# A change to a kernel

A Trainium2 kernel in raw Bass. Each change is traced through the code before it is run; then its result is given, and at the end why.

## The inputs

From the reference program:

~~~python
kernel_name = 'mk_recurrent_d1_jaxref_r8_b9789c'
_drawn_inputs = setup_inputs
def setup_inputs(seed: int=0):
    np.random.seed(seed)
    _w = jnp.asarray
    def _L0_attn_setup():
        import jax, jax.numpy as jnp
        import numpy as np
        import math
        B, T, D_IN, D_OUT = (2, 256, 512, 512)
        N_HEADS, N_KV = (32, 8)
        HEAD_DIM = D_OUT // N_HEADS
        GROUP_SIZE = N_HEADS // N_KV
        ROPE_BASE = 500000.0
        CTX = 256
        def _rope_tables(head_dim, base, seq_len):
            inv_freq = 1.0 / base ** (jnp.arange(0, head_dim, 2, dtype=jnp.float32) / head_dim)
            t = jnp.arange(seq_len, dtype=jnp.float32)
            freqs = jnp.einsum('i,j->ij', t, inv_freq)
            return (jnp.cos(freqs), jnp.sin(freqs))
        def _apply_rope(x, cos, sin):
            x1, x2 = jnp.split(x, 2, axis=-1)
            c = cos[None, None]
            s = sin[None, None]
            return jnp.concatenate([x1 * c - x2 * s, x1 * s + x2 * c], axis=-1)
        key = jax.random.key(seed)
        ks = jax.random.split(key, 5)
        scale = 0.02
        return {'x': jax.random.normal(ks[0], (B, T, D_IN), dtype=jnp.float32), 'Wq': jax.random.normal(ks[1], (D_IN, D_OUT), dtype=jnp.float32) * scale, 'Wk': jax.random.normal(ks[2], (D_IN, N_KV * HEAD_DIM), dtype=jnp.float32) * scale, 'Wv': jax.random.normal(ks[3], (D_IN, N_KV * HEAD_DIM), dtype=jnp.float32) * scale, 'Wo': jax.random.normal(ks[4], (D_OUT, D_OUT), dtype=jnp.float32) * scale}
    _L0_attn_in = _L0_attn_setup()
    def _L0_ffn_setup():
        import jax, jax.numpy as jnp
        import numpy as np
        GROUP_SIZE = 128
        THRESHOLD = 0.5
        EPS = 1e-08
        def ternary_quantize_groupwise(w):
            out_f, in_f = w.shape
            num_groups = in_f // GROUP_SIZE
            g = w.reshape(out_f, num_groups, GROUP_SIZE)
            scale = jnp.maximum(jnp.mean(jnp.abs(g), axis=-1, keepdims=True), EPS)
            w_norm = g / scale
            q = jnp.where(w_norm > THRESHOLD, 1.0, jnp.where(w_norm < -THRESHOLD, -1.0, 0.0))
            return (q * scale).reshape(out_f, in_f)
        key = jax.random.key(seed)
        k1, k2 = jax.random.split(key)
        x = jax.random.normal(k1, (2, 256, 512), dtype=jnp.float32)
        weight = jax.random.normal(k2, (512, 512), dtype=jnp.float32)
        return {'x': x, 'weight': weight}
    _L0_ffn_in = _L0_ffn_setup()
    _d = {'L0_attn_x': _L0_attn_in['x'], 'L0_attn_Wq': _L0_attn_in['Wq'], 'L0_attn_Wk': _L0_attn_in['Wk'], 'L0_attn_Wv': _L0_attn_in['Wv'], 'L0_attn_Wo': _L0_attn_in['Wo'], 'L0_ffn_weight': _L0_ffn_in['weight']}
    _x0 = _d['L0_attn_x']
    _d['L0_attn_x'] = jax.random.normal(jax.random.fold_in(jax.random.key(seed), 1), (1, 1024, 512), dtype=_x0.dtype)
    del _x0
    return _d
def setup_inputs(seed=0):
    import zlib
    import numpy as np
    out = dict(_drawn_inputs(seed))
    spreads = {}
    factors = {}
    for name, (base, spread) in spreads.items():
        noise = np.random.default_rng([zlib.crc32(name.encode()), seed]).standard_normal(out[name].shape)
        drawn = base * np.exp(spread * noise) if base else spread * noise
        out[name] = jnp.asarray(drawn.astype(out[name].dtype))
    for name, factor in factors.items():
        out[name] = (out[name] * factor).astype(out[name].dtype)
    return out
~~~

## The kernel

This version passes the check below.

~~~python
from contextlib import ExitStack
import numpy as np
import concourse.bass as bass
from concourse import mybir
F32 = mybir.dt.float32
BF16 = mybir.dt.bfloat16
ALU = mybir.AluOpType
ACT = mybir.ActivationFunctionType
AX = mybir.AxisListType
P = 128
D = 512
DC = D // P
T = 1024
NT = T // P
NH = 32
NG = 8
HG = NH // NG
HD = D // NH
HALF = HD // 2
QK = D + NG * HD
QKV = QK + NG * HD
QKH = NH + NG
NPROD = 6
KS = NPROD * HD
KM = KS + 3
QUANT = 128
NQ = D // QUANT
THRESHOLD = 0.5
SCALE_EPS = 1e-8
LN_EPS = 1e-5
SM_SCALE = 1.0 / float(np.sqrt(HD))
LOWEST = -3.0e38
ROPE_BASE = 500000.0
UNITS = NT * (NT + 1) // 2
SPAN = 512 // P
Q_SLOT = (0, 0, 0, 1, 1, 2)
K_SLOT = (0, 1, 2, 0, 1, 0)
TURN_BANKS = (0, 5)
PROJ_BANKS = (1, 3)
STACK_BANKS = (6, 7)
SCORE_BANKS = (0, 1, 2)
MAX_BANKS = (3, 4)
ACC_BANKS = (5, 6)
ROW_BANK = 7
MERGE_BANK = 3
OUT_BANKS = (4, 7)
PROBS = 4
def first_unit(s):
    return s * (s + 1) // 2
def max_chunks(s):
    return [(half, j) for half in range(s // SPAN + 1) for j in range(HG)]
def chunks_before(s):
    return sum(len(max_chunks(r)) for r in range(s))
CHUNKS = chunks_before(NT)
def attention_steps():
    lead = 14.0
    steps = []
    cost = {}
    for s in range(NT):
        for half, j in max_chunks(s):
            width = min(s + 1 - half * SPAN, SPAN) * P
            cost[s, half, j] = width / 0.96 + 70
    whole, at = sum(cost.values()), 0.0
    for (s, half, j), c in cost.items():
        steps.append((at / whole * UNITS - lead, "max", (s, half, j)))
        at += c
        if (half, j) == max_chunks(s)[-1]:
            steps.append((at / whole * UNITS - lead, "split", (s,)))
            steps.append((at / whole * UNITS - lead + 3.05, "row", (s,)))
    lag = 2.5
    for s in range(NT):
        for kt in range(s + 1):
            u = first_unit(s) + kt
            steps.append((u, "score", (s, kt)))
            steps.append((u + lag, "value", (s, kt)))
        steps.append((u + lag + 0.1, "drain", (s,)))
        steps.append((u + lag + 1.6, "turn", (s,)))
    first = first_unit(NT - 1)
    steps.append((first + SPAN - 1 + lag + 0.2 - UNITS, "load", (0,)))
    steps.append((UNITS - 1 + lag + 0.2 - UNITS, "load", (1,)))
    return sorted(steps, key=lambda x: x[0])
STEPS = attention_steps()
def steps_within(start, stop, spans):
    found = [(time + UNITS * dg, dg, kind, args) for dg in spans for time, kind, args in STEPS
             if start <= time + UNITS * dg < stop]
    return [x[1:] for x in sorted(found, key=lambda x: x[0])]
PROLOGUE = steps_within(-UNITS, 0, (0,))
FIRST_BODY = steps_within(0, UNITS, (0, 1))
BODY = steps_within(0, UNITS, (-1, 0, 1))
LAST_BODY = steps_within(0, UNITS, (-1, 0))
EPILOGUE = steps_within(UNITS, 2 * UNITS, (0,))
def attention(eng, steps):
    def walk(plan, g):
        for dg, kind, args in plan:
            if kind in steps:
                steps[kind](g + dg, *args)
    walk(FIRST_BODY, 0)
    with eng.Fori(1, NG - 1) as g:
        walk(BODY, g)
    walk(LAST_BODY, NG - 1)
    walk(EPILOGUE, NG - 1)
def prologue(steps, linear=None):
    for i, (_, kind, args) in enumerate(PROLOGUE):
        for n in range(DC):
            if linear and i == len(PROLOGUE) * n // DC:
                linear(NT - DC + n)
        if kind in steps:
            steps[kind](0, *args)
def wait(eng, sem, value):
    if not isinstance(value, int) or value > 0:
        eng.wait_ge(sem, value)
def pass_waits(eng, sem):
    eng.sem_inc(sem, 1)
def build(nc, x, wq, wk, wv, wo, weight, rope_cos, rope_sin, out):
    with ExitStack() as ctx:
        def sb(name, shape, dt=F32):
            return ctx.enter_context(nc.sbuf_tensor(name, shape, dt))
        def sem(name):
            return ctx.enter_context(nc.semaphore(name))
        x_sb = sb("x_sb", [P, NT, D])
        xn = sb("xn", [P, 2, D])
        xnT = sb("xnT", [P, DC, T])
        w_qkv = sb("w_qkv", [P, DC, QKV])
        w_lin = sb("w_lin", [P, DC, D])
        w_linT = sb("w_linT", [P, DC, D])
        w_out = w_linT
        cos_sb = sb("cos_sb", [P, NT, HD])
        sin_sb = sb("sin_sb", [P, NT, HD])
        gate = sb("gate", [P, NT, D])
        qst = sb("qst", [KM, NG * NT * HG * P], BF16)
        kst = sb("kst", [KM, NG * T], BF16)
        v_all = sb("v_all", [P, NG * NT * HD])
        v_grp = sb("v_grp", [P, NT, 2 * HD])
        ident = sb("ident", [P, P])
        ident_b = sb("ident_b", [P, P], BF16)
        causal = sb("causal", [P, SPAN * P])
        stats = sb("stats", [P, NT, 6])
        mean_var = sb("mean_var", [P, NT, 2])
        var_eps = sb("var_eps", [P, NT])
        std = sb("std", [P, NT])
        rstd = sb("rstd", [P, NT])
        q_sum = sb("q_sum", [P, DC * NQ])
        q_scale = sb("q_scale", [P, DC * NQ])
        q_above = sb("q_above", [P, DC * NQ])
        q_below = sb("q_below", [P, DC * NQ])
        w_pos = sb("w_pos", [P, D])
        w_neg = sb("w_neg", [P, D])
        rope_a = sb("rope_a", [P, QK])
        rope_b = sb("rope_b", [P, QK])
        roped = sb("roped", [P, QK])
        rest = sb("rest", [P, QK])
        parts = sb("parts", [P, 2, QKH, NPROD, HD], BF16)
        z_exp = sb("z_exp", [P, D])
        z_den = sb("z_den", [P, D])
        top = sb("top", [P, 2, 2, HG])
        top_rest = sb("top_rest", [P, 2, HG])
        top_parts = sb("top_parts", [P, 2, HG, 3], BF16)
        seen = xn
        probs = w_lin
        drained = sb("drained", [P, 2, P])
        rden = sb("rden", [P, 2, HG])
        attn = xnT[:, :, :].rearrange("p c t -> p (c t)")
        attnT = w_qkv[:, 0:2, 0:D]
        gated = w_qkv[:, 2:4, 0:D]
        bank = ctx.enter_context(nc.psum_tensor("bank", [P, 8, 512], F32))
        banks_flat = bank[:, :, :].rearrange("p b n -> p (b n)")
        x_in = [sem(f"x_in{t}") for t in range(NT)]
        wqkv_in, wout_in, wlin_in, rope_in, out_done = map(sem, ("wqkv_in", "wout_in", "wlin_in", "rope_in", "out_done"))
        zeroed, ident_ready, causal_ready, ones_ready = map(sem, ("zeroed", "ident_ready", "causal_ready", "ones_ready"))
        stats_done, mean_done, eps_done, std_done, rstd_done, xn_done = map(
            sem, ("stats_done", "mean_done", "eps_done", "std_done", "rstd_done", "xn_done"))
        quant_step, signs_done, quant_done = map(sem, ("quant_step", "signs_done", "quant_done"))
        turned, turn_copied, qkv_done = map(sem, ("turned", "turn_copied", "qkv_done"))
        rope_done, roped_done, high_done, rest_done, mid_done, low_done = map(
            sem, ("rope_done", "roped_done", "high_done", "rest_done", "mid_done", "low_done"))
        stacked, stack_out_a, stack_out_v = map(sem, ("stacked", "stack_out_a", "stack_out_v"))
        z_done, zexp_done, zden_done, zrec_done, gate_done = map(
            sem, ("z_done", "zexp_done", "zden_done", "zrec_done", "gate_done"))
        max_scored, max_taken, split_step, row_turned, row_placed = map(
            sem, ("max_scored", "max_taken", "split_step", "row_turned", "row_placed"))
        v_loaded, scored, exp_done, masked, valued, acc_drained, acc_turned, rden_done, divided = map(
            sem, ("v_loaded", "scored", "exp_done", "masked", "valued", "acc_drained", "acc_turned", "rden_done", "divided"))
        pool_passed, dve_passed = sem("pool_passed"), sem("dve_passed")
        merged, merge_copied, projected, gated_done, summed = map(
            sem, ("merged", "merge_copied", "projected", "gated_done", "summed"))
        def q_rows(p0, p1, g, s, j=0, n=HG):
            return qst[p0:p1, bass.ds(g * (NT * HG * P) + (s * HG + j) * P, n * P)]
        def k_rows(p1, g, kt, n=1):
            return kst[0:p1, bass.ds(g * T + kt * P, n * P)]
        def tile_no(g, s):
            return g * NT + s
        def unit_no(g, s, kt):
            return g * UNITS + first_unit(s) + kt
        def chunk_no(g, s, half, j):
            return g * CHUNKS + chunks_before(s) + half * HG + j
        def heads(ap):
            return ap.rearrange("p (h d) -> p h d", d=HD)
        def z_bank(t):
            return TURN_BANKS[t % 2]
        def stack_src(n, b):
            flat = bank[0:KS, STACK_BANKS[n % 2], :].bitcast(BF16)
            return flat.rearrange("p (g n) -> p g n", g=2 if b < NH // 8 else NG)
        def stack_dst(t, b):
            if b < NH // 8:
                return qst[0:KS, :].rearrange("p (g t n) -> p g t n", g=NG, t=NT)[:, 2 * b:2 * b + 2, t, :]
            return kst[0:KS, :].rearrange("p (g t n) -> p g t n", g=NG, t=NT)[:, :, t, :]
        block = ctx.enter_context(nc.Block())
        @block.sync
        def _(sp):
            x_rows = x.rearrange("a (t p) d -> p (a t) d", p=P)
            for t in range(2):
                sp.dma_start(x_sb[:, t, :], x_rows[:, t, :]).then_inc(x_in[t], 16)
            sp.dma_start(w_qkv[:, :, 0:D], wq.rearrange("(c p) n -> p c n", p=P)).then_inc(wqkv_in, 16)
            sp.dma_start(w_lin[:, :, :], weight.rearrange("(c p) n -> p c n", p=P)).then_inc(wlin_in, 16)
            for t in range(2, NT):
                sp.dma_start(x_sb[:, t, :], x_rows[:, t, :]).then_inc(x_in[t], 16)
            sp.wait_ge(z_done, NT)
            sp.dma_start(w_out[:, :, :], wo.rearrange("(c p) n -> p c n", p=P)).then_inc(wout_in, 16)
            out_rows = out.rearrange("a (t p) d -> p (a t) d", p=P)
            for t in range(NT):
                sp.wait_ge(summed, t + 1)
                sp.dma_start(out_rows[:, t, :], x_sb[:, t, :]).then_inc(out_done, 16)
            sp.wait_ge(out_done, 16 * NT)
        @block.gpsimd
        def _(pool):
            pool.memset(v_grp[:, :, HD:2 * HD], 1.0).then_inc(ones_ready, 1)
            for m in (ident, ident_b, causal):
                pool.memset(m[:, :], 0.0).then_inc(zeroed, 1)
            pool.wait_ge(zeroed, 3)
            for m in (ident, ident_b):
                pool.affine_select(out=m[:, :], in_=m[:, :], compare_op=ALU.not_equal, fill=1.0, base=0,
                                   pattern=[[-1, P]], channel_multiplier=1).then_inc(ident_ready, 1)
            last_tile = causal[:, (SPAN - 1) * P:SPAN * P]
            pool.affine_select(out=last_tile, in_=last_tile, compare_op=ALU.is_ge, fill=LOWEST, base=0,
                               pattern=[[-1, P]], channel_multiplier=1).then_inc(causal_ready, 1)
            pool.wait_ge(causal_ready, 1)
            pool.memset(kst[KS:KM, :], 1.0).then_inc(ones_ready, 1)
            pool.wait_ge(ones_ready, 2)
            def quantise(c):
                pool.wait_ge(signs_done, c + 1)
                pool.tensor_tensor(w_lin[:, c, :], w_pos[:, :], w_neg[:, :], ALU.subtract).then_inc(quant_done, 1)
            quantise(0)
            for t in range(NT):
                pool.wait_ge(rope_done, t + 1)
                if t >= 1:
                    pool.wait_ge(high_done, t)
                pool.tensor_tensor(roped[:, :], rope_a[:, :], rope_b[:, :], ALU.add).then_inc(roped_done, 1)
                if t + 1 < DC:
                    quantise(t + 1)
                pool.wait_ge(mid_done, t + 1)
                stk = parts[:, t % 2]
                pool.tensor_tensor(stk[:, 0:NH, 5, :], heads(rest[:, 0:D]), stk[:, 0:NH, 3, :], ALU.subtract)
                pool.tensor_tensor(stk[:, NH:QKH, 2, :], heads(rest[:, D:QK]), stk[:, NH:QKH, 1, :],
                                   ALU.subtract).then_inc(low_done, 1)
            def split(g, s):
                n = tile_no(g, s)
                pool.wait_ge(max_taken, chunk_no(g, s, *max_chunks(s)[-1]) + 1)
                wait(pool, row_turned, n - 1)
                pass_waits(pool, pool_passed)
                t0, t1 = top[:, s % 2, s // SPAN, :], top_rest[:, s % 2, :]
                part = [top_parts[:, s % 2, :, i] for i in range(3)]
                pool.tensor_scalar(part[0], t0, -1.0, None, ALU.mult).then_inc(split_step, 1)
                pool.wait_ge(split_step, n * 5 + 1)
                pool.tensor_tensor(t1, t0, part[0], ALU.add).then_inc(split_step, 1)
                pool.wait_ge(split_step, n * 5 + 2)
                pass_waits(pool, pool_passed)
                pool.tensor_scalar(part[1], t1, -1.0, None, ALU.mult).then_inc(split_step, 1)
                pool.wait_ge(split_step, n * 5 + 3)
                pool.tensor_tensor(t1, t1, part[1], ALU.add).then_inc(split_step, 1)
                pool.wait_ge(split_step, n * 5 + 4)
                pass_waits(pool, pool_passed)
                pool.tensor_scalar(part[2], t1, -1.0, None, ALU.mult).then_inc(split_step, 1)
            def load(g, half):
                before = first_unit(NT - 1) + SPAN if half == 0 else UNITS
                wait(pool, valued, (g - 1) * UNITS + before)
                n = SPAN * HD
                pool.tensor_copy(v_grp[:, half * SPAN:(half + 1) * SPAN, 0:HD],
                                 heads(v_all[:, bass.ds(g * (2 * n) + half * n, n)])).then_inc(v_loaded, 1)
            def mask(g, s, kt):
                if kt < s:
                    return
                u = unit_no(g, s, kt)
                pool.wait_ge(exp_done, u + 1)
                pass_waits(pool, pool_passed)
                p = probs[:, (first_unit(s) + kt) % PROBS, :].rearrange("p (h q) -> p h q", h=HG)
                pool.affine_select(out=p, in_=p, compare_op=ALU.is_ge, fill=0.0, base=0,
                                   pattern=[[0, HG], [1, P]], channel_multiplier=-1).then_inc(masked, 1)
            steps = {"split": split, "load": load, "score": mask}
            pool.wait_ge(rope_done, NT)
            prologue(steps)
            attention(pool, steps)
        @block.scalar
        def _(act):
            for w, lo, hi in ((wk, D, QK), (wv, QK, QKV)):
                act.dma_start(w_qkv[:, :, lo:hi], w.rearrange("(c p) n -> p c n", p=P)).then_inc(wqkv_in, 16)
            for sbuf, dram in ((cos_sb, rope_cos), (sin_sb, rope_sin)):
                act.dma_start(sbuf[:, :, :], dram).then_inc(rope_in, 16)
            def deviation(t):
                act.wait_ge(eps_done, t + 1)
                act.activation(std[:, t:t + 1], var_eps[:, t:t + 1], ACT.Sqrt).then_inc(std_done, 1)
            turn_count = 0
            def turn_out(dst):
                nonlocal turn_count
                act.wait_ge(turned, turn_count + 1)
                src = bank[:, TURN_BANKS[turn_count % 2], :].rearrange("p (c n) -> p c n", c=DC)
                act.activation(dst, src, ACT.Copy).then_inc(turn_copied, 1)
                turn_count += 1
            def x_out(t):
                turn_out(xnT[:, :, t * P:(t + 1) * P])
            def high(t):
                act.wait_ge(roped_done, t + 1)
                if t >= 2:
                    act.wait_ge(stacked, QKH // 8 * (t - 1))
                stk = parts[:, t % 2]
                q, k = heads(roped[:, 0:D]).unsqueeze(2), heads(roped[:, D:QK]).unsqueeze(2)
                act.activation(stk[:, 0:NH, 0:3, :], q.broadcast_to([P, NH, 3, HD]), ACT.Copy)
                act.activation(stk[:, NH:QKH, 0:4:3, :], k.broadcast_to([P, NG, 2, HD]), ACT.Copy)
                act.activation(stk[:, NH:QKH, 5:6, :], k, ACT.Copy).then_inc(high_done, 1)
            def stack_out(t):
                for b in range(QKH // 8):
                    n = t * (QKH // 8) + b
                    if n % 2 == 0:
                        act.wait_ge(stacked, n + 1)
                        act.activation(stack_dst(t, b), stack_src(n, b), ACT.Copy).then_inc(stack_out_a, 1)
            def z_exponential(t):
                act.wait_ge(z_done, t + 1)
                if t >= 1:
                    act.wait_ge(zden_done, t)
                act.activation(z_exp[:, :], bank[:, z_bank(t), :], ACT.Exp, scale=-1.0).then_inc(zexp_done, 1)
            deviation(0)
            deviation(1)
            x_out(0)
            x_out(1)
            for t in range(NT):
                if t < NT // 2 - 1:
                    deviation(2 * t + 2)
                    deviation(2 * t + 3)
                    x_out(2 * t + 2)
                    x_out(2 * t + 3)
                high(t)
                if t < DC:
                    turn_out(w_linT[:, :, t * P:(t + 1) * P])
                else:
                    z_exponential(t - DC)
                if t >= 1:
                    stack_out(t - 1)
            stack_out(NT - 1)
            def exponential(g, s, kt):
                u = unit_no(g, s, kt)
                k = first_unit(s) + kt
                act.wait_ge(scored, u + 1)
                wait(act, valued, u + 1 - PROBS)
                act.activation(probs[:, k % PROBS, :], bank[:, SCORE_BANKS[k % 3], :], ACT.Exp,
                               scale=SM_SCALE).then_inc(exp_done, 1)
            def place_rows(g, s):
                act.wait_ge(row_turned, tile_no(g, s) + 1)
                act.activation(q_rows(KS, KM, g, s), bank[KS:KM, ROW_BANK, 0:HG * P // 2].bitcast(BF16),
                               ACT.Copy).then_inc(row_placed, 1)
            def drain(g, s):
                n = tile_no(g, s)
                act.wait_ge(valued, unit_no(g, s, s) + 1)
                wait(act, acc_turned, n - 1)
                act.activation(drained[:, s % 2, :], bank[:, ACC_BANKS[s % 2], 0:P], ACT.Copy).then_inc(acc_drained, 1)
            steps = {"score": exponential, "row": place_rows, "drain": drain}
            prologue(steps, z_exponential)
            attention(act, steps)
            for t in range(NT):
                act.wait_ge(merged, t + 1)
                if t >= 2:
                    act.wait_ge(projected, t - 1)
                act.activation(attnT[:, t % 2, :], bank[:, MERGE_BANK, :], ACT.Copy).then_inc(merge_copied, 1)
        @block.vector
        def _(dve):
            def normalise(t):
                dve.wait_ge(x_in[t], 16)
                dve.bn_stats(stats[:, t, :], x_sb[:, t, :]).then_inc(stats_done, 1)
                dve.wait_ge(stats_done, t + 1)
                dve.bn_aggr(mean_var[:, t, :], stats[:, t, :]).then_inc(mean_done, 1)
                dve.wait_ge(mean_done, t + 1)
                dve.tensor_scalar(var_eps[:, t:t + 1], mean_var[:, t, 1:2], LN_EPS, None, ALU.add).then_inc(eps_done, 1)
                dve.wait_ge(std_done, t + 1)
                dve.reciprocal(rstd[:, t:t + 1], std[:, t:t + 1]).then_inc(rstd_done, 1)
                dve.wait_ge(rstd_done, t + 1)
                if t >= 2:
                    dve.wait_ge(turned, x_turns_before(t - 2) + 1)
                dve.tensor_scalar(xn[:, t % 2, :], x_sb[:, t, :], mean_var[:, t, 0:1], rstd[:, t:t + 1],
                                  ALU.subtract, ALU.mult).then_inc(xn_done, 1)
            def quantise(c):
                if c >= 1:
                    dve.wait_ge(quant_done, c)
                for i in range(NQ):
                    n, cols = c * NQ + i, slice(i * QUANT, (i + 1) * QUANT)
                    dve.tensor_scalar(w_pos[:, cols], w_lin[:, c, cols], q_above[:, n:n + 1], q_scale[:, n:n + 1],
                                      ALU.is_gt, ALU.mult)
                    last = dve.tensor_scalar(w_neg[:, cols], w_lin[:, c, cols], q_below[:, n:n + 1],
                                             q_scale[:, n:n + 1], ALU.is_lt, ALU.mult)
                last.then_inc(signs_done, 1)
            normalise(0)
            normalise(1)
            dve.wait_ge(wlin_in, 16)
            dve.tensor_reduce(q_sum[:, :], w_lin[:, :, :].rearrange("p c (n k) -> p (c n) k", k=QUANT), AX.X, ALU.add,
                              apply_absolute_value=True).then_inc(quant_step, 1)
            dve.wait_ge(quant_step, 1)
            dve.tensor_scalar(q_scale[:, :], q_sum[:, :], 1.0 / QUANT, SCALE_EPS, ALU.mult, ALU.max).then_inc(quant_step, 1)
            dve.wait_ge(quant_step, 2)
            dve.tensor_scalar(q_above[:, :], q_scale[:, :], THRESHOLD, None, ALU.mult).then_inc(quant_step, 1)
            dve.tensor_scalar(q_below[:, :], q_scale[:, :], -THRESHOLD, None, ALU.mult).then_inc(quant_step, 1)
            dve.wait_ge(quant_step, 4)
            quantise(0)
            def rotate(t):
                dve.wait_ge(qkv_done, t + 1)
                b = PROJ_BANKS[t % 2] * 512
                qk = heads(banks_flat[:, b:b + QK])
                a, r = heads(rope_a[:, :]), heads(rope_b[:, :])
                def over_heads(table, lo, hi):
                    return table[:, t, lo:hi].unsqueeze(1).broadcast_to([P, QKH, hi - lo])
                dve.tensor_tensor(a, qk, over_heads(cos_sb, 0, HD), ALU.mult)
                dve.tensor_tensor(r[:, :, 0:HALF], qk[:, :, HALF:HD], over_heads(sin_sb, 0, HALF), ALU.mult)
                dve.tensor_tensor(r[:, :, HALF:HD], qk[:, :, 0:HALF], over_heads(sin_sb, HALF, HD), ALU.mult)
                v = v_all[:, :].rearrange("p (g t d) -> p g t d", g=NG, t=NT)[:, :, t, 0:HD]
                dve.tensor_copy(v, heads(banks_flat[:, b + QK:b + QKV])).then_inc(rope_done, 1)
            def mid(t):
                dve.wait_ge(high_done, t + 1)
                if t >= 1:
                    dve.wait_ge(low_done, t)
                stk = parts[:, t % 2]
                dve.tensor_tensor(heads(rest[:, :]), heads(roped[:, :]), stk[:, :, 0, :], ALU.subtract).then_inc(rest_done, 1)
                dve.wait_ge(rest_done, t + 1)
                q, k = heads(rest[:, 0:D]).unsqueeze(2), heads(rest[:, D:QK]).unsqueeze(2)
                dve.tensor_copy(stk[:, 0:NH, 3:5, :], q.broadcast_to([P, NH, 2, HD]))
                dve.tensor_copy(stk[:, NH:QKH, 1:5:3, :], k.broadcast_to([P, NG, 2, HD])).then_inc(mid_done, 1)
            def stack_out(t):
                for b in range(QKH // 8):
                    n = t * (QKH // 8) + b
                    if n % 2 == 1:
                        dve.wait_ge(stacked, n + 1)
                        dve.tensor_copy(stack_dst(t, b), stack_src(n, b)).then_inc(stack_out_v, 1)
            def gating(t):
                dve.wait_ge(zexp_done, t + 1)
                dve.tensor_scalar(z_den[:, :], z_exp[:, :], 1.0, None, ALU.add).then_inc(zden_done, 1)
                dve.wait_ge(zden_done, t + 1)
                dve.reciprocal(z_den[:, :], z_den[:, :]).then_inc(zrec_done, 1)
                dve.wait_ge(zrec_done, t + 1)
                dve.tensor_tensor(gate[:, t, :], bank[:, z_bank(t), :], z_den[:, :], ALU.mult).then_inc(gate_done, 1)
            dve.wait_ge(rope_in, 32)
            for t in range(NT):
                if t < NT // 2 - 1:
                    normalise(2 * t + 2)
                    normalise(2 * t + 3)
                rotate(t)
                if t + 1 < DC:
                    quantise(t + 1)
                if t >= 1:
                    stack_out(t - 1)
                mid(t)
                if t >= DC:
                    gating(t - DC)
            stack_out(NT - 1)
            def maximum(g, s, half, j):
                n, c = tile_no(g, s), chunk_no(g, s, half, j)
                dve.wait_ge(max_scored, c + 1)
                if (half, j) == (0, 0):
                    wait(dve, split_step, (n - 1) * 5)
                b = MAX_BANKS[(chunks_before(s) + half * HG + j) % 2]
                tiles = s + 1 - half * SPAN
                to = top[:, s % 2, half, j:j + 1]
                if tiles > SPAN:
                    dve.tensor_reduce(to, bank[:, b, :], AX.X, ALU.max).then_inc(max_taken, 1)
                    return
                start = LOWEST
                if half:
                    dve.wait_ge(max_taken, chunk_no(g, s, 0, j) + 1)
                    start = top[:, s % 2, 0, j:j + 1]
                pass_waits(dve, dve_passed)
                w = tiles * P
                dve.tensor_tensor_reduce(seen[:, b % 2, 0:w], bank[:, b, 0:w], causal[:, SPAN * P - w:], 1.0, start,
                                         ALU.add, ALU.max, to).then_inc(max_taken, 1)
            def divide(g, s):
                n = tile_no(g, s)
                dve.wait_ge(acc_turned, n + 1)
                res = bank[:, ACC_BANKS[s % 2], P:2 * P].rearrange("p (h d) -> p h d", h=HG)
                r = rden[:, s % 2, :]
                dve.reciprocal(r, res[:, :, HD]).then_inc(rden_done, 1)
                dve.wait_ge(rden_done, n + 1)
                to = attn[:, bass.ds(g * (HG * HD) + s * D, HG * HD)]
                dve.tensor_tensor(heads(to), res[:, :, 0:HD], r.unsqueeze(2).broadcast_to([P, HG, HD]),
                                  ALU.mult).then_inc(divided, 1)
            dve.wait_ge(causal_ready, 1)
            steps = {"max": maximum, "turn": divide}
            prologue(steps, gating)
            attention(dve, steps)
            for t in range(NT):
                dve.wait_ge(projected, t + 1)
                dve.tensor_tensor(gated[:, t % 2, :], bank[:, OUT_BANKS[t % 2], :], gate[:, t, :], ALU.mult).then_inc(gated_done, 1)
                dve.wait_ge(gated_done, t + 1)
                dve.tensor_tensor(x_sb[:, t, :], gated[:, t % 2, :], x_sb[:, t, :], ALU.add).then_inc(summed, 1)
        @block.tensor
        def _(pe):
            turn_count = 0
            def turn(src):
                nonlocal turn_count
                wait(pe, turn_copied, turn_count - 1)
                for c in range(DC):
                    last = pe.transpose(bank[:, TURN_BANKS[turn_count % 2], c * P:(c + 1) * P],
                                        src[:, c * P:(c + 1) * P], ident[:, :])
                last.then_inc(turned, 1)
                turn_count += 1
            def x_turn(t):
                pe.wait_ge(xn_done, t + 1)
                turn(xn[:, t % 2, :])
            def project(t):
                pe.wait_ge(turn_copied, x_turns_before(t) + 1)
                if t >= 2:
                    pe.wait_ge(rope_done, t - 1)
                b = PROJ_BANKS[t % 2]
                for lo, hi, dst in ((0, D, b), (D, QKV, b + 1)):
                    for c in range(DC):
                        last = pe.matmul(bank[:, dst, 0:hi - lo], xnT[:, c, t * P:(t + 1) * P], w_qkv[:, c, lo:hi],
                                         start=(c == 0), stop=(c == DC - 1))
                last.then_inc(qkv_done, 1)
            def linear(t):
                if t == 0:
                    pe.wait_ge(turn_copied, turn_count)
                if t >= 2:
                    pe.wait_ge(gate_done, t - 1)
                for c in range(DC):
                    last = pe.matmul(bank[:, z_bank(t), :], xnT[:, c, t * P:(t + 1) * P], w_linT[:, c, :],
                                     start=(c == 0), stop=(c == DC - 1))
                last.then_inc(z_done, 1)
            def stack(t):
                pe.wait_ge(low_done, t + 1)
                pe.wait_ge(mid_done, t + 1)
                pe.wait_ge(high_done, t + 1)
                for b in range(QKH // 8):
                    n = t * (QKH // 8) + b
                    wait(pe, stack_out_v if n % 2 else stack_out_a, n // 2)
                    dst = bank[0:KS, STACK_BANKS[n % 2], :].bitcast(BF16)
                    for i in range(8):
                        last = pe.transpose(dst[:, i * P:(i + 1) * P],
                                            parts[:, t % 2, 8 * b + i].rearrange("p n d -> p (n d)"), ident_b[:, :])
                    last.then_inc(stacked, 1)
            pe.wait_ge(ident_ready, 2)
            x_turn(0)
            x_turn(1)
            pe.wait_ge(wqkv_in, 48)
            for t in range(NT):
                project(t)
                if t < NT // 2 - 1:
                    x_turn(2 * t + 2)
                    x_turn(2 * t + 3)
                if t < DC:
                    pe.wait_ge(quant_done, t + 1)
                    turn(w_lin[:, t, :])
                else:
                    linear(t - DC)
                if t >= 1:
                    stack(t - 1)
            stack(NT - 1)
            def score_for_max(g, s, half, j):
                c = chunks_before(s) + half * HG + j
                wait(pe, max_taken, chunk_no(g, s, half, j) - 1)
                n = min(s + 1 - half * SPAN, SPAN)
                pe.matmul(bank[:, MAX_BANKS[c % 2], 0:n * P], q_rows(0, KS, g, s, j, 1), k_rows(KS, g, half * SPAN, n),
                          start=True, stop=True).then_inc(max_scored, 1)
            def turn_rows(g, s):
                n = tile_no(g, s)
                pe.wait_ge(split_step, (n + 1) * 5)
                wait(pe, row_placed, n)
                dst = bank[KS:KM, ROW_BANK, 0:HG * P // 2].bitcast(BF16)
                for j in range(HG):
                    last = pe.transpose(dst[:, j * P:(j + 1) * P], top_parts[:, s % 2, j, :], ident_b[:, :])
                last.then_inc(row_turned, 1)
            def score(g, s, kt):
                u, k = unit_no(g, s, kt), first_unit(s) + kt
                if kt == 0:
                    pe.wait_ge(row_placed, tile_no(g, s) + 1)
                wait(pe, exp_done, u - 2)
                pe.matmul(bank[:, SCORE_BANKS[k % 3], :], k_rows(KM, g, kt), q_rows(0, KM, g, s),
                          start=True, stop=True).then_inc(scored, 1)
            def value(g, s, kt):
                u, k = unit_no(g, s, kt), first_unit(s) + kt
                if kt == 0:
                    wait(pe, divided, tile_no(g, s) - 1)
                if (s, kt) in ((0, 0), (SPAN, SPAN)):
                    pe.wait_ge(v_loaded, 2 * g + 1 + (s > 0))
                pe.wait_ge(exp_done, u + 1)
                if kt == s:
                    pe.wait_ge(masked, tile_no(g, s) + 1)
                for j in range(HG):
                    last = pe.matmul(bank[j * 2 * HD:(j + 1) * 2 * HD, ACC_BANKS[s % 2], 0:P], v_grp[:, kt, :],
                                     probs[:, k % PROBS, j * P:(j + 1) * P], start=(kt == 0), stop=(kt == s))
                last.then_inc(valued, 1)
            def turn_back(g, s):
                pe.wait_ge(acc_drained, tile_no(g, s) + 1)
                pe.transpose(bank[:, ACC_BANKS[s % 2], P:2 * P], drained[:, s % 2, :], ident[:, :]).then_inc(acc_turned, 1)
            steps = {"max": score_for_max, "row": turn_rows, "score": score, "value": value, "turn": turn_back}
            pe.wait_ge(stack_out_a, NT * (QKH // 8) // 2)
            pe.wait_ge(stack_out_v, NT * (QKH // 8) // 2)
            pe.wait_ge(ones_ready, 2)
            prologue(steps, linear)
            pe.wait_ge(gate_done, NT)
            attention(pe, steps)
            pe.wait_ge(wout_in, 16)
            def merge(t):
                pe.wait_ge(divided, tile_no(NG - 1, t) + 1)
                wait(pe, merge_copied, t)
                for c in range(DC):
                    last = pe.transpose(bank[:, MERGE_BANK, c * P:(c + 1) * P],
                                        attn[:, t * D + c * P:t * D + (c + 1) * P], ident[:, :])
                last.then_inc(merged, 1)
            merge(0)
            for t in range(NT):
                if t + 1 < NT:
                    merge(t + 1)
                pe.wait_ge(merge_copied, t + 1)
                wait(pe, gated_done, t - 1)
                for c in range(DC):
                    last = pe.matmul(bank[:, OUT_BANKS[t % 2], :], attnT[:, t % 2, c * P:(c + 1) * P], w_out[:, c, :],
                                     start=(c == 0), stop=(c == DC - 1))
                last.then_inc(projected, 1)
def x_turns_before(t):
    return t + max(0, t // 2 - 1)
def rope_tables():
    inv = (1.0 / ROPE_BASE ** (np.arange(0, HD, 2, dtype=np.float32) / np.float32(HD))).astype(np.float32)
    freqs = np.arange(T, dtype=np.float32)[:, None] * inv[None, :]
    cos, sin = np.cos(freqs).astype(np.float32), np.sin(freqs).astype(np.float32)
    def by_tile(a):
        return np.ascontiguousarray(a.reshape(NT, P, HD).transpose(1, 0, 2))
    return by_tile(np.concatenate([cos, cos], 1)), by_tile(np.concatenate([-sin, sin], 1))
_INS = ["L0_attn_x", "L0_attn_Wq", "L0_attn_Wk", "L0_attn_Wv", "L0_attn_Wo", "L0_ffn_weight"]
def kernel(**inputs):
    import concourse.bacc as bacc
    from concourse.bass_utils import run_bass_kernel_spmd
    nc = bacc.Bacc("TRN2", target_bir_lowering=False, num_devices=1)
    arrays = {name: np.ascontiguousarray(inputs[name]) for name in _INS}
    arrays["rope_cos"], arrays["rope_sin"] = rope_tables()
    args = [nc.dram_tensor(name, a.shape, mybir.dt.from_np(a.dtype), kind="ExternalInput").ap()
            for name, a in arrays.items()]
    out = nc.dram_tensor("out", (1, T, D), F32, kind="ExternalOutput").ap()
    build(nc, *args, out)
    got = run_bass_kernel_spmd(nc, [arrays], core_ids=[0])
    return got.results[0]["out"]
~~~

## The check

Each version is built for the chip and then run in the instruction-level simulator with its race detector on. The run must end, and the outputs must be finite and agree with the reference within bounds. A version can fail by a data race, a semaphore race, a deadlock, NaN or inf, wrong values, a read of memory that it has not written, or a refusal by the build. The simulator fills memory that was never written with NaN and refuses most reads of bytes that still belong to an earlier tile. The race detector takes semaphore waits and drains, with what follows from them, as order. Queue order serves between TensorE's matmuls and transposes, except in the row-tile case below; on another engine it does not order a compute instruction's write after an earlier compute instruction's read, whatever the distance. It also counts as data races, when nothing orders them, two engines on one PSUM bank and 32-partition quadrant, reads included; two matmuls from different row tiles of one tiling mode into one bank and quadrant; and two Pool instructions in which different Q7 cores both read or both write the same 16 partitions, the cores being counted from each operand's start partition. A wait on an engine's compute instruction covers its earlier compute instructions. Most reads of SBUF or PSUM bytes last written under another tensor's name are refused, padding included.

## Change 1, to the kernel above

~~~diff
--- before.py
+++ after.py
@@ -101,8 +101,8 @@
     walk(EPILOGUE, NG - 1)
 def prologue(steps, linear=None):
     for i, (_, kind, args) in enumerate(PROLOGUE):
-        for n in range(DC):
-            if linear and i == len(PROLOGUE) * n // DC:
+        for n in range(1, DC):
+            if linear and i == len(PROLOGUE) * (n - 1) // (DC - 1):
                 linear(NT - DC + n)
         if kind in steps:
             steps[kind](0, *args)
@@ -150,8 +150,7 @@
         roped = sb("roped", [P, QK])
         rest = sb("rest", [P, QK])
         parts = sb("parts", [P, 2, QKH, NPROD, HD], BF16)
-        z_exp = sb("z_exp", [P, D])
-        z_den = sb("z_den", [P, D])
+        tanh_z = sb("tanh_z", [P, 2, D])
         top = sb("top", [P, 2, 2, HG])
         top_rest = sb("top_rest", [P, 2, HG])
         top_parts = sb("top_parts", [P, 2, HG, 3], BF16)
@@ -174,8 +173,7 @@
         rope_done, roped_done, high_done, rest_done, mid_done, low_done = map(
             sem, ("rope_done", "roped_done", "high_done", "rest_done", "mid_done", "low_done"))
         stacked, stack_out_a, stack_out_v = map(sem, ("stacked", "stack_out_a", "stack_out_v"))
-        z_done, zexp_done, zden_done, zrec_done, gate_done = map(
-            sem, ("z_done", "zexp_done", "zden_done", "zrec_done", "gate_done"))
+        z_done, tanh_done, gate_done = map(sem, ("z_done", "tanh_done", "gate_done"))
         max_scored, max_taken, split_step, row_turned, row_placed = map(
             sem, ("max_scored", "max_taken", "split_step", "row_turned", "row_placed"))
         v_loaded, scored, exp_done, masked, valued, acc_drained, acc_turned, rden_done, divided = map(
@@ -322,11 +320,11 @@
                     if n % 2 == 0:
                         act.wait_ge(stacked, n + 1)
                         act.activation(stack_dst(t, b), stack_src(n, b), ACT.Copy).then_inc(stack_out_a, 1)
-            def z_exponential(t):
+            def z_tanh(t):
                 act.wait_ge(z_done, t + 1)
-                if t >= 1:
-                    act.wait_ge(zden_done, t)
-                act.activation(z_exp[:, :], bank[:, z_bank(t), :], ACT.Exp, scale=-1.0).then_inc(zexp_done, 1)
+                if t >= 2:
+                    act.wait_ge(gate_done, t - 1)
+                act.activation(tanh_z[:, t % 2, :], bank[:, z_bank(t), :], ACT.Tanh, scale=0.5).then_inc(tanh_done, 1)
             deviation(0)
             deviation(1)
             x_out(0)
@@ -337,13 +335,15 @@
                     deviation(2 * t + 3)
                     x_out(2 * t + 2)
                     x_out(2 * t + 3)
+                if t >= 2:
+                    stack_out(t - 2)
                 high(t)
                 if t < DC:
                     turn_out(w_linT[:, :, t * P:(t + 1) * P])
                 else:
-                    z_exponential(t - DC)
-                if t >= 1:
-                    stack_out(t - 1)
+                    z_tanh(t - DC)
+            stack_out(NT - 2)
+            z_tanh(NT - DC)
             stack_out(NT - 1)
             def exponential(g, s, kt):
                 u = unit_no(g, s, kt)
@@ -362,7 +362,7 @@
                 wait(act, acc_turned, n - 1)
                 act.activation(drained[:, s % 2, :], bank[:, ACC_BANKS[s % 2], 0:P], ACT.Copy).then_inc(acc_drained, 1)
             steps = {"score": exponential, "row": place_rows, "drain": drain}
-            prologue(steps, z_exponential)
+            prologue(steps, z_tanh)
             attention(act, steps)
             for t in range(NT):
                 act.wait_ge(merged, t + 1)
@@ -436,25 +436,24 @@
                         dve.wait_ge(stacked, n + 1)
                         dve.tensor_copy(stack_dst(t, b), stack_src(n, b)).then_inc(stack_out_v, 1)
             def gating(t):
-                dve.wait_ge(zexp_done, t + 1)
-                dve.tensor_scalar(z_den[:, :], z_exp[:, :], 1.0, None, ALU.add).then_inc(zden_done, 1)
-                dve.wait_ge(zden_done, t + 1)
-                dve.reciprocal(z_den[:, :], z_den[:, :]).then_inc(zrec_done, 1)
-                dve.wait_ge(zrec_done, t + 1)
-                dve.tensor_tensor(gate[:, t, :], bank[:, z_bank(t), :], z_den[:, :], ALU.mult).then_inc(gate_done, 1)
+                dve.wait_ge(tanh_done, t + 1)
+                dve.scalar_tensor_tensor(gate[:, t, :], tanh_z[:, t % 2, :], 1.0, bank[:, z_bank(t), :],
+                                         ALU.add, ALU.mult).then_inc(gate_done, 1)
             dve.wait_ge(rope_in, 32)
             for t in range(NT):
+                rotate(t)
+                if t >= 2:
+                    stack_out(t - 2)
                 if t < NT // 2 - 1:
                     normalise(2 * t + 2)
                     normalise(2 * t + 3)
-                rotate(t)
                 if t + 1 < DC:
                     quantise(t + 1)
-                if t >= 1:
-                    stack_out(t - 1)
                 mid(t)
                 if t >= DC:
                     gating(t - DC)
+            stack_out(NT - 2)
+            gating(NT - DC)
             stack_out(NT - 1)
             def maximum(g, s, half, j):
                 n, c = tile_no(g, s), chunk_no(g, s, half, j)
@@ -491,7 +490,8 @@
             attention(dve, steps)
             for t in range(NT):
                 dve.wait_ge(projected, t + 1)
-                dve.tensor_tensor(gated[:, t % 2, :], bank[:, OUT_BANKS[t % 2], :], gate[:, t, :], ALU.mult).then_inc(gated_done, 1)
+                dve.scalar_tensor_tensor(gated[:, t % 2, :], bank[:, OUT_BANKS[t % 2], :], 0.5, gate[:, t, :],
+                                         ALU.mult, ALU.mult).then_inc(gated_done, 1)
                 dve.wait_ge(gated_done, t + 1)
                 dve.tensor_tensor(x_sb[:, t, :], gated[:, t % 2, :], x_sb[:, t, :], ALU.add).then_inc(summed, 1)
         @block.tensor
@@ -545,6 +545,8 @@
             pe.wait_ge(wqkv_in, 48)
             for t in range(NT):
                 project(t)
+                if t >= 2:
+                    stack(t - 2)
                 if t < NT // 2 - 1:
                     x_turn(2 * t + 2)
                     x_turn(2 * t + 3)
@@ -553,8 +555,8 @@
                     turn(w_lin[:, t, :])
                 else:
                     linear(t - DC)
-                if t >= 1:
-                    stack(t - 1)
+            stack(NT - 2)
+            linear(NT - DC)
             stack(NT - 1)
             def score_for_max(g, s, half, j):
                 c = chunks_before(s) + half * HG + j
~~~

### Trace

1. The hunks, in order.
   - `prologue`: the `linear` loop runs n = 1..3, so it issues `linear(5..7)`. The ACT and DVE callbacks follow the same loop.
   - Buffers: `z_exp` and `z_den` (4 KiB per partition together) become `tanh_z` [P, 2, D] (4 KiB).
   - Semaphores: `zexp_done`, `zden_done` and `zrec_done` go; `tanh_done` comes.
   - ACT: `z_tanh` writes slot t % 2 of `tanh_z` from bank 0 or 5 and waits for `gate_done`.
   - ACT loop: `stack_out(t - 2)` sits after the x_out pair and before `high(t)`. The tail is `stack_out(6)`, `z_tanh(4)`, `stack_out(7)`.
   - DVE: `gating` is one `scalar_tensor_tensor`. The loop is `rotate(t)`, `stack_out(t - 2)`, the `normalise` pair, `quantise`, `mid`, `gating`. The tail is `stack_out(6)`, `gating(4)`, `stack_out(7)`.
   - DVE end: `gated` takes a factor of 0.5.
   - PE loop: `project(t)`, `stack(t - 2)`, the `x_turn` pair, then turn or linear. The tail is `stack(6)`, `linear(4)`, `stack(7)`.

2. Prologue and arithmetic. The main loops reach linear, tanh and gating for t = 0..3, the tails add 4, and the prologue adds 5, 6 and 7 at i = 0, L//3 and 2L//3. Eight in total on each engine. The identity z·sigmoid(z) = 0.5·z·(1 + tanh(z/2)) matches scale=0.5, the add of 1.0 and the later factor of 0.5. Values hold.

3. Operands of the new instructions. `gating` reads one SBUF tensor and one PSUM tensor. The final multiply reads one PSUM bank and `gate` in SBUF. That keeps within the Trainium skill's PSUM page, which allows a VectorE instruction at most one tensor input from PSUM. Legal.

4. Reuse of `tanh_z`. `z_tanh(t)` writes slot t % 2 after `act.wait_ge(gate_done, t - 1)`, which covers gating(0..t-2). For t = 2 the value 1 covers gating(0), the last reader of slot 0. The z bank is reused by `linear(t)` after `gate_done >= t - 1` as well, and gating(t-2) itself waited for tanh(t-2). This closes.

5. Does rotate moving ahead of `normalise` stall or race in trips 0 and 1? At t = 0, `rotate(0)` needs `qkv_done` 1. `project(0)` needs `turn_copied` 1, which x_out(0) supplies before the loop. Then `normalise(2)` waits for `turned` 1 and std_done 3. ACT is at deviation(2), so it supplies that. x_turn(2) and x_turn(3) follow, `high(0)` gets roped_done 1, and `mid(0)` gets high_done 1. At t = 1 the same chain runs with normalise(4), (5) and x_turn(4), (5). `rotate(1)` overwrites `rope_a` after mid(0) waited for high_done 1, which follows roped_done 1, so Pool has finished reading it. Trips 0 and 1 complete.

6. Trip 2 on PE. `project(2)` needs `turn_copied` 3 and `rope_done` 1; both arrive. Next comes `stack(0)`, ahead of `x_turn(6)`. low_done, mid_done and high_done at 1 are met by trip 0. Inside, `wait(pe, stack_out_v if n % 2 else stack_out_a, n // 2)` gives:
   - n = 0: value 0, no wait; bank 6; `stacked` = 1.
   - n = 1: value 0, no wait; bank 7; `stacked` = 2.
   - n = 2: waits for `stack_out_a >= 1`.
   
   PE cannot pass n = 2 until ACT has copied n = 0 out.

7. Who increments `stack_out_a` first? Only ACT, in `stack_out(0)` at n = 0. ACT in trip 2 first meets `if t < NT // 2 - 1`, which is 2 < 3 and true. It therefore runs `deviation(6)`, `deviation(7)`, `x_out(6)`, `x_out(7)`, and only then `stack_out(0)`. Can ACT get through those four?

8. `deviation(6)` waits for `eps_done >= 7`, which is incremented in DVE's `normalise(6)`. In DVE's trip 2 the order is `rotate(2)`, `stack_out(0)`, then `normalise(6)`. DVE takes the odd n: n = 1 waits for `stacked >= 2`, which is met, and sets `stack_out_v` to 1. n = 3 waits for `stacked >= 4`. PE stands at `stacked` = 2, so DVE stops there and `normalise(6)` is not reached. `eps_done` stays at 6.

9. The cycle is thus: PE waits for `stack_out_a` 1 from ACT, ACT waits for `eps_done` 7 from DVE, and DVE waits for `stacked` 4 from PE. Could a different interleaving escape? All three are blocking waits in fixed program order on their own queues, and each counter has a single source. No schedule avoids them.

10. A second edge closes a cycle even without DVE. ACT's `x_out(6)` waits for `turned`. The turns run x0, x1, x2, x3, w0, x4, x5, w1, x6, so it needs 9. PE issues x_turn(6) only after all five groups of `stack(0)`, and group n = 2 needs ACT's later `stack_out(0)`. So PE and ACT block each other by themselves.

11. Did the order before the change avoid this? There PE issued x_turn(6) and x_turn(7) in trip 2 before stack(1), and ACT's x_out(6) came before its stack_out(1), so the two queues agreed. In the changed version PE puts the stack before the x turns, while ACT puts stack_out after the x copies. Only DVE was moved to match PE.

12. Remaining places, briefly. `high(t)` waits for `stacked >= 5 * (t - 1)`, which covers stack(t-2) for the reused half of `parts`. In the tails PE, ACT and DVE agree: stack 6, linear 4, stack 7. The end wait of 20 on each stack_out semaphore matches 40 groups. None of these is reached.

13. Weighing: no race or value fault appears in trips 0 and 1, and the opposite ordering in trip 2 is certain on every schedule. The forecast is a run that stops with PE at n = 2 of `stack(0)`, ACT at `deviation(6)` and DVE at n = 3 of `stack_out(0)`.

Verdict before the run: it deadlocks (chance of passing: 2 in 100).

### Result

The version deadlocked.

~~~text
DeadlockException: Deadlock detected!
simulate(): machine quiescent with 55 timeline(s) still parked — deadlock:
  core 0 I-121: parked on SemWait { wait: SyncWait { sync_type: semaphore, id: 124, ant_name: Some("signs_done"), wait_mode: sem_ge_imm, wait_value: Some(4), wait_reg: None }, receive_overhead_ns: 35 }
  core 0 I-1660: parked on SemWait { wait: SyncWait { sync_type: semaphore, id: 135, ant_name: Some("stacked"), wait_mode: sem_ge_imm, wait_value: Some(4), wait_reg: None }, receive_overhead_ns: 7 }
  core 0 I-2701: parked on SemWait { wait: SyncWait { sync_type: semaphore, id: 136, ant_name: Some("stack_out_a"), wait_mode: sem_ge_imm, wait_value: Some(1), wait_reg: None }, receive_overhead_ns: 29 }
[cut]
~~~

## Trying a fix

Steps 7 to 10 found it. I-2701, `stack_out_a` 1, is PE at n = 2; I-1660, `stacked` 4, is DVE at n = 3; I-121, `signs_done` 4, is Pool's `quantise(3)` behind DVE. ACT's `stack_out(t - 2)` must precede `deviation` and `x_out`.

~~~diff
--- before.py
+++ after.py
@@ -331,4 +331,6 @@
             x_out(1)
             for t in range(NT):
+                if t >= 2:
+                    stack_out(t - 2)
                 if t < NT // 2 - 1:
                     deviation(2 * t + 2)
@@ -336,6 +338,4 @@
                     x_out(2 * t + 2)
                     x_out(2 * t + 3)
-                if t >= 2:
-                    stack_out(t - 2)
                 high(t)
                 if t < DC:
~~~

All three queues now take the stack groups before the normalise, deviation and x turn work, so in trip 2 ACT serves n = 0, 2 and 4 and DVE serves n = 1 and 3. `stacked` reaches 5 before `high(2)`; no count or buffer changes. The later trips, tails and prologue agree in order. The remaining risk is a race or a value fault in the tanh path that the deadlock hid, which the traced waits make unlikely. Chance of passing: 90 in 100.

The patched version passed the check.

The run confirms that the checked program ends without a deadlock, race or value fault; it was not run on a chip. The patch cures the cycle and removes no wait. It reorders only trip 2, where ACT's `stack_out(0)` now precedes `deviation(6)` to `x_out(7)`. "must precede" holds only while PE and DVE keep their new order; moving `stack(t - 2)` and DVE's `stack_out(t - 2)` back would be another place.

## Why change 1 failed

The deciding rule comes from the code: blocking waits sit in a fixed order per engine, so a consumer has to free a bank before it waits, directly or through another engine, for work that the producer issues after refilling that bank. Before the change, PE, ACT and DVE each put the x-tile work of a trip ahead of its stack groups, and that shared order kept the rule.

A chip would hang too (not run): the Trainium skill's page on debugging hangs lists unsatisfiable semaphore waits as a cause.

The trace in hindsight. The forecast of a deadlock was right. Steps 6 to 8 decided it and hold; the PE and DVE positions match the message, while ACT's was derived from the code. Recounted: `eps_done` is 6 after six `normalise` calls, and the turn of x6 is the 9th increment of `turned`. Step 10's shorter cycle, between PE and ACT alone, also holds in the code. The patched version keeps the tanh gating, the `tanh_z` slots and the tail order, and its pass bears out steps 2 to 4 and 12 for the simulator.

To carry over. When work that hands PSUM banks between engines is moved within software-pipelined loops, write the first trip of each queue that contains it side by side, and check that every consumer drains a bank before it waits, directly or through another engine, for anything that the producer issues only after refilling that bank.
